# A change to a kernel

A Trainium2 kernel in raw Bass. Each change is traced through the code before it is run; then its result is given, and at the end why.

## The inputs

From the reference program:

~~~python
kernel_name = 'mk_conv_preact_d2_conv_nchw512_e6a6fe'
~~~

The reference program's inputs, by name, type and shape:

~~~text
x: float32 [16, 512, 64, 64]
L0_conv_K_w: float32 [49, 512]
L0_conv_K_b: float32 [49]
L0_conv_conv0_w: float32 [512, 512]
L0_conv_conv0_b: float32 [512]
L0_conv_ln_w: float32 [512, 7, 7]
L0_conv_ln_b: float32 [512, 7, 7]
L0_conv_conv1_w: float32 [512, 512]
L0_conv_conv1_b: float32 [512]
L1_conv_WA: float32 [128, 512]
L1_conv_bA: float32 [128]
L1_conv_WB: float32 [128, 512]
L1_conv_bB: float32 [128]
L1_conv_WV: float32 [128, 512]
L1_conv_bV: float32 [128]
L1_conv_WR: float32 [512, 128]
L1_conv_bR: float32 [512]
~~~

## The kernel

This version passes the check below. Parts that the changes do not touch are left out, as marked.

~~~python
from contextlib import ExitStack
import concourse.bass as bass
from concourse import mybir
F32 = mybir.dt.float32
F16 = mybir.dt.float16
ALU = mybir.AluOpType
ACT = mybir.ActivationFunctionType
AX = mybir.AxisListType
P = 128
B, C, H, W = 16, 512, 64, 64
HW = H * W
CT = C // P
K = 7
KK = K * K
S = 4
PHASES = S * S
A = H // S
PIX = A * A
PHASED = PHASES * 2 * PIX
CHUNK = 512
CHUNKS = HW // CHUNK
GC = P // PHASES
PC = 2 * GC
PAIRS = C // PC
PPT = P // PC
BATCH = 4
NT = HW // P
R = 3
SROW = 16
RCOL = 3 * S
FPAD = 436
RROW = 2 * R * S * SROW
TOEP = 2 * R * R * P
BUILDS = R * S
ROW_BLOCKS = (1, 0, 2)
assert RROW + (S - 1) * (SROW + 1) <= FPAD
GROUP = C // 32
MID = C // 4
QKV = 3 * MID
EPS = 1e-5
K_SCALE = 256.0
W_SCALE = 32.0
X_RING, T_RING, Y_RING, B_RING = 4, 2, 2, 4
OUTS = CT * CHUNKS
O_RING, O_LEAD = 8, 4
POOL_VU = 6
FETCHES = (CT * PHASES - POOL_VU, CT * PHASES)
RAW_SLOTS = 6
NR = 4
LAG = 3
AHEAD = 2 * CT
class Chain:
    def __init__(self, eng, sem, per_image):
        self.eng, self.sem, self.per, self.n, self.i = eng, sem, per_image, 0, None
    def after(self, ins):
        self.n += 1
        ins.then_inc(self.sem, 1)
        self.eng.wait_ge(self.sem, self.n if self.i is None else self.base + self.i * self.per + self.n)
    def loop(self, i):
        if self.i is None:
            self.base = self.n
        self.n, self.i = 0, i
    def close(self):
        assert self.n == self.per, self.n
def conv_attention_program(nc, x, KwT, Kb, c0T, c0b, lnw, lnb, c1T, c1b, w1T, b1, WRT, bR, out):
    DVE_PER = 59
    with ExitStack() as ctx:
        def sb(name, shape, dt):
            return ctx.enter_context(nc.sbuf_tensor(name, shape, dt))
        def sem(name):
            return ctx.enter_context(nc.semaphore(name))
        X = sb("X", [P, CT, HW], F32)
        N = sb("N", [P, CT, PHASED], F16)
        YN = sb("YN", [P, HW], F32)
        CW = YN[:, :].rearrange("p (l t o) -> p l t o", l=2, t=CT)
        V = YN[:, :]
        XS = sb("XS", [P, 2 * X_RING * 2 * PIX], F16)
        XT = XS[:, 0:NR * 2 * C].rearrange("p (r n) -> p r n", r=NR)
        GT = XS[:, 0:2 * C].bitcast(F32)
        GD = XS[:, 2 * C:2 * C + 2 * MID].bitcast(F32)
        RAW = sb("RAW", [P, 2, 2 * BATCH, RROW], F16)
        TW = sb("TW", [P, T_RING, 2 * TOEP], F16)
        YS = sb("YS", [P, Y_RING, CHUNK], F32)
        raw = RAW[:, :, :, :].rearrange("p a b c -> p (a b c)")
        assert RAW_SLOTS * CHUNK * 2 <= 4 * BATCH * RROW
        STG = [raw[:, k * 2 * CHUNK:(k + 1) * 2 * CHUNK].bitcast(F32) for k in range(RAW_SLOTS)] + [
            XS[:, k * 2 * CHUNK:(k + 1) * 2 * CHUNK].bitcast(F32) for k in (2, 3)]
        FR = sb("FR", [P, CT, FPAD], F16)
        FRD = nc.dram_tensor("filters", [C, FPAD], F16)
        filters = FRD.ap().rearrange("(t p) n -> p t n", p=P)
        X1D = nc.dram_tensor("layer0", [C, HW], F32)
        layer0 = X1D.ap().rearrange("(t p) n -> p t n", p=P)
        arena = TW[:, :, :].rearrange("p a b -> p (a b)")
        LGf = arena[:, 0:2 * NT * KK].bitcast(F32)
        LG = LGf.rearrange("p (n k) -> p n k", k=KK)
        EX = arena[:, 2 * NT * KK:4 * NT * KK].rearrange("p (n h k) -> p n h k", h=2, k=KK)
        TB = arena[:, 0:NR * 2 * QKV].bitcast(F32).rearrange("p (r n) -> p r n", r=NR)
        AE = arena[:, NR * 2 * QKV:NR * 4 * QKV].bitcast(F32).rearrange("p (r n) -> p r n", r=NR)
        tail = max(4 * NT * KK, NR * 4 * QKV)
        assert tail + 4 * CHUNK <= T_RING * 2 * TOEP and Y_RING == 2 and NR == 4
        XN = [YS[:, 0, :], YS[:, 1, :],
# ... lines 102 to 104 left out
        WR = sb("WR", [P, C], F32)
        LW, LB = sb("LW", [P, CT, KK], F32), sb("LB", [P, CT, KK], F32)
        KB = sb("KB", [P, KK], F32)
        B1 = sb("B1", [P, QKV], F32)
        C0B, C1B, RB = sb("C0B", [P, CT], F32), sb("C1B", [P, CT], F32), sb("RB", [P, CT], F32)
        ID = sb("ID", [P, P], F32)
        IDh = sb("IDh", [P, P], F16)
        GM = sb("GM", [P, P], F32)
        ONE = sb("ONE", [P, P], F32)
        MK = sb("MK", [P, GC * S], F16)
        F0, F1 = sb("F0", [P, CT, KK], F32), sb("F1", [P, CT, KK], F32)
        ST = sb("ST", [P, CT, 8, 6], F32)
        MV = sb("MV", [P, CT, 2], F32)
        NS = sb("NS", [P, 6, CT], F32)
        NRM = sb("NRM", [P, 2, CT], F32)
        MX4 = sb("MX4", [P, 4, KK], F32)
        MX, MC, DG = sb("MX", [P, KK], F32), sb("MC", [P, 1], F32), sb("DG", [P, KK], F32)
        SE, RD = sb("SE", [P, KK], F32), sb("RD", [P, KK], F32)
        SC, RSC = sb("SC", [P, CT], F32), sb("RSC", [P, CT], F32)
        NM, SS, RR = (sb(n, [P, NR, 2], F32) for n in ("NM", "SS", "RR"))
        bank = [ctx.enter_context(nc.psum_tensor(f"bank{k}", [P, 512], F32)) for k in range(8)]
        half = [b[:, :].bitcast(F16) for b in bank]
        weights_in = sem("weights_in")
        turnstile = sem("turnstile")
# ... lines 129 to 135 left out
        rr_ready = sem("rr_ready")
        dve = sem("dve")
        stats = sem("stats")
        stats_pe = sem("stats_pe")
        stats_in = sem("stats_in")
        var_ready, root_ready = sem("var_ready"), sem("root_ready")
        norm_ready = sem("norm_ready")
        xn_ready, hi_ready, lo_ready = sem("xn_ready"), sem("hi_ready"), sem("lo_ready")
        lg_done, lg_read = sem("lg_done"), sem("lg_read")
        mx_part = sem("mx_part")
        mx_in, mx_pe = sem("mx_in"), sem("mx_pe")
        lg_shifted, e_ready, eh_ready, el_ready = (sem(n) for n in ("lg_shifted", "e_ready", "eh_ready", "el_ready"))
        t_done = sem("t_done")
        t_read = [sem("t_read_even"), sem("t_read_odd")]
        filters_done = sem("filters_done")
        f_in, f_pe = sem("f_in"), sem("f_pe")
        fr_ready = sem("fr_ready")
        fr_stored = sem("fr_stored")
        xs_in = [sem(f"xs_in{k}") for k in range(X_RING)]
        raw_in = [sem(f"raw_in{k}") for k in range(2)]
        raw_pool_in = sem("raw_pool_in")
        toep_ready = sem("toep_ready")
        conv_done = sem("conv_done")
        ys_ready = sem("ys_ready")
        y_in = [sem(f"y_in{k}") for k in range(Y_RING)]
        x1_added = sem("x1_added")
        ab_done, tb_ready, nm_ready, exp_done = (sem(n) for n in ("ab_done", "tb_ready", "nm_ready", "exp_done"))
        a_scaled, v_scaled = sem("a_scaled"), sem("v_scaled")
        gd_done, v_done, v_read = sem("gd_done"), sem("v_done"), sem("v_read")
        gt_in, gt_pe = sem("gt_in"), sem("gt_pe")
        o_done, o_added = sem("o_done"), sem("o_added")
        block = ctx.enter_context(nc.Block())
        def apart(eng):
            eng.sem_inc(turnstile, 1)
        def rows(t, k):
            half, u = divmod(k, S)
            return bass.AP(X, t * HW + (half * H // 2 + u) * W, [[CT * HW, P], [S * W, A // 2], [1, W]])
        def by_column(v):
            return v.rearrange("p (n v) -> p v n", v=S)
        def phased(t, k, lo):
            half, u = divmod(k, S)
            return bass.AP(N, t * PHASED + (u * 2 + lo) * PIX + half * P, [[CT * PHASED, P], [S * 2 * PIX, S], [1, P]])
        def pixels(t, nt, lo):
            half, u, v = nt // 16, nt // 4 % 4, nt % 4
            at = t * PHASED + ((v * S + u) * 2 + lo) * PIX + half * P
            return bass.AP(N, at, [[CT * PHASED, P], [1, P]])
        KTf = YN[:, 0:CT * KK].rearrange("p (t k) -> p t k", t=CT)
        W1f = YN[:, CT * KK:CT * (KK + QKV)].rearrange("p (t k) -> p t k", t=CT)
        def shifted(b, vu):
            v, u = divmod(vu, S)
            return (bass.AP(RAW, (vu * 2 + b % 2) * 2 * BATCH * RROW,
                            [[PHASES * 4 * BATCH * RROW, GC], [RROW, 2 * BATCH], [1, RROW]]),
                    bass.AP(FRD, b * BATCH * PC * FPAD + v * SROW + u, [[FPAD, GC], [GC * FPAD, 2 * BATCH], [1, RROW]]))
        @block.sync
        def _(sp):
            loads = [(KTf, KwT), (W1f, w1T), (WR[:, :], WRT), (LW[:, :, :], lnw), (LB[:, :, :], lnb),
                     (C0B[:, :], c0b), (C1B[:, :], c1b), (RB[:, :], bR),
                     (KB[:, :], Kb.partition_broadcast(P)), (B1[:, :], b1.partition_broadcast(P))]
            for dst, src in loads:
                sp.dma_start(dst, src).then_inc(weights_in, 16)
            def load(i, h):
                for t in range(CT):
                    src = x[bass.ds(i, 1), t * P:(t + 1) * P, h * (HW // 2):(h + 1) * (HW // 2)]
                    sp.dma_start(X[:, t, h * (HW // 2):(h + 1) * (HW // 2)],
                                 src.rearrange("o c n -> (o c) n")).then_inc(x_in[t][h], 16)
            def fetch(i, k):
                t, j = divmod(k, CHUNKS)
                sp.wait_ge(out_stored[k % O_RING], (i * (OUTS // O_RING) + k // O_RING + 1) * 16)
                sp.dma_start(STG[k % O_RING], layer0[:, t, j * CHUNK:(j + 1) * CHUNK]
                             ).then_inc(x1_in[k % O_RING], 16)
            def keep(i, t):
                sp.wait_ge(x1_added, (i * CT + t + 2) * 16)
                sp.dma_start(layer0[:, t, :], X[:, t, :]).then_inc(x1_stored, 16)
            for r in range(O_RING):
                sp.sem_inc(out_stored[r], 16)
            for h in range(2):
                load(0, h)
            sp.wait_ge(weights_split, 1)
            def image(i, more):
                sp.wait_ge(o_done, (i + 1) * OUTS)
                sp.dma_start(CW[:, 0, :, :], c0T).then_inc(cw_in, 16)
                sp.dma_start(CW[:, 1, :, :], c1T).then_inc(cw_in, 16)
                sp.wait_ge(filters_done, i * NT + NT)
                apart(sp)
                def fetch_filters(b):
                    if b == 0:
                        sp.wait_ge(fr_ready, i + 1)
                        sp.dma_start(filters, FR[:, :, :]).then_inc(fr_stored, 16)
                        sp.wait_ge(fr_stored, (i + 1) * 16)
                    if b >= 2:
                        sp.wait_ge(toep_ready, i * PAIRS * BUILDS + ((b - 1) * BATCH + T_RING) * BUILDS)
                    if b == 0:
                        for r in range(RAW_SLOTS):
                            sp.wait_ge(out_stored[r], (i * (OUTS // O_RING) + 1) * 16)
                            apart(sp)
                    apart(sp)
                    for vu in range(PHASES - POOL_VU if b == 0 else PHASES):
                        sp.dma_start(*shifted(b, vu)).then_inc(raw_in[b % 2], 16)
                for k in range(PAIRS):
                    t, q = divmod(k, PPT)
                    sp.wait_ge(conv_done, i * PAIRS + k + 1)
                    for h in range(2):
                        xo, first = (2 * (q % X_RING) + h) * 2 * PIX, q * PC + h * GC
                        sp.dma_start(XS[:, xo:xo + 2 * PIX], bass.AP(N, t * PHASED + first * CT * PHASED,
# ... lines 240 to 244 left out
                    if k % 4 == 1 and k > 4:
                        fetch_filters(k // 4 + 1) if k // 4 + 1 < 2 * CT else None
                    if k >= PPT and k % PPT == 7:
                        keep(i, k // PPT - 1)
                keep(i, CT - 1)
                sp.wait_ge(x1_stored, (i + 1) * CT * 16)
                apart(sp)
                for k in range(O_RING):
                    fetch(i, k)
# ... lines 254 to 264 left out
            with sp.Fori(0, B - 1) as i:
                image(i, True)
            image(B - 1, False)
            for r in range(O_RING):
                sp.wait_ge(out_stored[r], (B * (OUTS // O_RING) + 1) * 16)
        @block.gpsimd
        def _(pool):
            n = 0
            def put(ins):
                nonlocal n
                n += 1
                ins.then_inc(pool_const, 1)
                pool.wait_ge(pool_const, n)
            put(pool.memset(ID[:, :], 0.0))
            put(pool.affine_select(out=ID[:, :], in_=ID[:, :], compare_op=ALU.not_equal, fill=1.0, base=0,
                                   pattern=[[-1, P]], channel_multiplier=1))
            put(pool.tensor_copy(IDh[:, :], ID[:, :]))
            put(pool.memset(ONE[:, :], 1.0))
            for m, size, wide, value in ((GM, GROUP, GROUP, 1.0 / GROUP), (MK, PHASES, S, 1.0)):
                v = m[:, :].rearrange("p (a b) -> p a b", b=wide)
                put(pool.memset(m[:, :], value))
                put(pool.affine_select(out=v, in_=v, compare_op=ALU.is_ge, fill=0.0, base=0,
                                       pattern=[[-size, P // size], [0, wide]], channel_multiplier=1))
                put(pool.affine_select(out=v, in_=v, compare_op=ALU.is_ge, fill=0.0, base=size - 1,
                                       pattern=[[size, P // size], [0, wide]], channel_multiplier=-1))
            put(pool.memset(FR[:, :, :], 0.0))
            assert n == POOL_CONST
            def split(i, layer, k):
                ph, t = divmod(k, CT)
                pool.wait_ge(lo_ready, (i * 2 + layer) * 32 + k + 1)
                apart(pool)
                o = XN[k % NR].rearrange("p (a w) -> p a w", w=W)
                pool.tensor_scalar(o, rows(t, ph), NRM[:, 0, t:t + 1], NRM[:, 1, t:t + 1],
                                   ALU.mult, ALU.add).then_inc(xn_ready, 1)
            def scaled(i, nt):
                s = nt % NR
                pool.wait_ge(rr_ready, i * NT + nt + 1)
                apart(pool)
                pool.tensor_scalar(AE[:, s, 2 * MID:], AE[:, s, 2 * MID:], RR[:, s, 1:2], None, ALU.mult).then_inc(v_scaled, 1)
            def split_image(i):
                pool.wait_ge(norm_ready, i * 2 + 1)
                for k in range(OUTS):
                    split(i, 0, k)
            def image(i, more):
                pool.wait_ge(fr_stored, (i + 1) * 16)
                for r in range(RAW_SLOTS // 2):
                    apart(pool)
                    pool.wait_ge(out_stored[r], (i * (OUTS // O_RING) + 1) * 16)
                apart(pool)
                for vu in range(PHASES - POOL_VU, PHASES):
                    pool.dma_start(*shifted(0, vu)).then_inc(raw_pool_in, 16)
                pool.wait_ge(norm_ready, i * 2 + 2)
                for k in range(AHEAD + 2):
                    split(i, 1, k)
# ... lines 319 to 331 left out
        def _(act):
# ... lines 333 to 336 left out
            def root(k):
                act.wait_ge(var_ready, k)
                act.activation(NS[:, 3, :], NS[:, 2, :], ACT.Sqrt).then_inc(root_ready, 1)
            def split(i, layer, k):
                ph, t = divmod(k, CT)
                act.wait_ge(xn_ready, (i * 2 + layer) * 32 + k + 1)
                act.activation(phased(t, ph, 0), by_column(XN[k % NR]), ACT.Copy).then_inc(hi_ready, 1)
            def transposed(i, nt):
                act.wait_ge(t_done, i * NT + nt + 1)
                if nt >= NR:
                    act.wait_ge(filters_done, i * NT + nt - NR + 1)
                if nt == 2:
                    act.wait_ge(out_stored[6], (i * (OUTS // O_RING) + 1) * 16)
                act.activation(XT[:, nt % NR, :], half[T_BANK[nt % NR]], ACT.Copy).then_inc(t_read[0], 1)
            def split_image(i):
                root(i * 3 + 1)
                for k in range(OUTS):
                    split(i, 0, k)
            def image(i, more):
# ... lines 356 to 366 left out
                with act.Fori(0, CT) as t:
                    for q in range(PPT):
# ... lines 369 to 371 left out
                        act.wait_ge(y_in[s], (i * 16 + t * 4 + q // 2 + 1) * 32)
                        act.activation(YS[:, s, :], bank[q % B_RING][:, :], ACT.Copy).then_inc(ys_ready, 1)
                        act.wait_ge(ys_ready, c + 1 + B_RING)
                        if q == 0:
# ... lines 376 to 382 left out
                def a_scale(nt):
                    s = nt % NR
                    act.wait_ge(rr_ready, i * NT + nt + 1)
                    act.activation(AE[:, s, 0:MID], TB[:, s, 0:MID], ACT.Copy, scale=RR[:, s, 0:1]).then_inc(a_scaled, 1)
                def v_out(q):
                    act.wait_ge(v_done, i * NT + 4 * q + 4)
                    half_, u = divmod(q, S)
                    act.activation(bass.AP(YN, (half_ * H // 2 + u) * W, [[HW, P], [1, S], [S * W, A // 2], [S, A]]),
                                   bank[5 + q % 2][:, :].rearrange("p (v a b) -> p v a b", v=S, b=A),
                                   ACT.Copy).then_inc(v_read, 1)
                for nt in range(NT):
# ... lines 394 to 412 left out
            with act.Fori(0, B - 1) as i:
                image(i, True)
            image(B - 1, False)
        @block.vector
        def _(v):
            ch = Chain(v, dve, DVE_PER)
            v.sem_inc(lo_ready, NR)
            v.sem_inc(x1_added, 16)
            v.sem_inc(o_added, OUTS)
            v.sem_inc(toep_ready, BUILDS * T_RING)
            v.wait_ge(weights_in, 16 * 10)
            for f, h, l, s in ((KTf, KTh, KTl, K_SCALE), (W1f, W1h, W1l, W_SCALE)):
                ch.after(v.tensor_scalar(h[:, :, :], f, s, None, ALU.mult))
                last = v.scalar_tensor_tensor(out=l[:, :, :], in0=f, scalar=s, in1=h[:, :, :],
                                              op0=ALU.mult, op1=ALU.subtract)
                ch.after(last)
            v.sem_inc(weights_split, 1)
            def norm(i, k, n):
                v.sem_inc(stats_in, 1)
                v.wait_ge(stats_pe, i * 6 + 2 * k + 1)
                gm, df, va, ro, y0, tt = (NS[:, j, 0:n] for j in range(6))
                avg = 1.0 if n > 1 else 1.0 / P
                ch.after(v.tensor_scalar(gm, bank[7][:, 0:n], avg, None, ALU.mult))
                ch.after(v.tensor_tensor(df, MV[:, 0:n, 0], gm, ALU.subtract))
                ch.after(v.tensor_tensor(df, df, df, ALU.mult))
                ch.after(v.tensor_tensor(df, df, MV[:, 0:n, 1], ALU.add))
                v.sem_inc(stats_in, 1)
                v.wait_ge(stats_pe, i * 6 + 2 * k + 2)
                v.tensor_scalar(va, bank[7][:, 0:n], avg, EPS, ALU.mult, ALU.add).then_inc(var_ready, 1)
                v.wait_ge(root_ready, i * 3 + k + 1)
                ch.after(v.reciprocal(y0, ro))
                ch.after(v.tensor_tensor(tt, y0, y0, ALU.mult))
                ch.after(v.tensor_tensor(tt, tt, va, ALU.mult))
                ch.after(v.tensor_scalar(tt, tt, -0.5, 1.5, ALU.mult, ALU.add))
                ch.after(v.tensor_tensor(NRM[:, 0, 0:n], y0, tt, ALU.mult))
                ch.after(v.scalar_tensor_tensor(out=NRM[:, 1, 0:n], in0=gm, scalar=-1.0, in1=NRM[:, 0, 0:n],
                                                op0=ALU.mult, op1=ALU.mult))
            def split(i, layer, k):
                ph, t = divmod(k, CT)
                v.wait_ge(hi_ready, (i * 2 + layer) * 32 + k + 1)
                v.tensor_tensor(phased(t, ph, 1), by_column(XN[k % NR]), phased(t, ph, 0),
                                ALU.subtract).then_inc(lo_ready, 1)
            def logits(i, j):
                v.wait_ge(lg_done, i * 4 + j + 1)
                v.scalar_tensor_tensor(
                    out=LG[:, j * 8:(j + 1) * 8, :], in0=bank[j % 2][:, 0:8 * KK].rearrange("p (n k) -> p n k", k=KK),
                    scalar=1.0 / K_SCALE, in1=KB[:, :].unsqueeze(1).to_broadcast([P, 8, KK]),
                    op0=ALU.mult, op1=ALU.add).then_inc(lg_read, 1)
                v.wait_ge(lg_read, i * 4 + j + 1)
                v.tensor_reduce(MX4[:, j, :], LG[:, j * 8:(j + 1) * 8, :].rearrange("p n k -> p k n"), AX.X,
                                ALU.max).then_inc(mx_part, 1)
            def wide(ap2, n):
                return ap2.unsqueeze(2).to_broadcast([P, CT, n])
            def transposed(i, nt):
                v.wait_ge(t_done, i * NT + nt + 1)
                if nt >= NR:
                    v.wait_ge(filters_done, i * NT + nt - NR + 1)
                if nt == 3:
                    v.wait_ge(out_stored[7], (i * (OUTS // O_RING) + 1) * 16)
                v.tensor_copy(XT[:, nt % NR, :], half[T_BANK[nt % NR]]).then_inc(t_read[1], 1)
            def measure_x(i, t, k):
                if k % 4 == 0:
                    v.wait_ge(x_in[t][k // 4], (i + 1) * 16)
                v.bn_stats(ST[:, t, k, :], X[:, t, k * 512:(k + 1) * 512]).then_inc(stats, 1)
            def norm_image(i):
                v.wait_ge(stats, i * 64 + 32)
                for t in range(CT):
                    apart(v)
                    ch.after(v.bn_aggr(MV[:, t, :], ST[:, t, :, :]))
                norm(i, 0, CT)
                v.sem_inc(norm_ready, 1)
            def split_image(i, add_out):
                for ph in range(CHUNKS):
                    for t in range(CT):
                        add_out(ph * CT + t)
                        split(i, 0, ph * CT + t)
                    if ph % 2 == 0 and ph >= 2:
                        logits(i, ph // 2 - 1)
                logits(i, 3)
            def image(i, more):
                ch.loop(i)
                v.wait_ge(mx_part, i * 4 + 4)
                ch.after(v.tensor_reduce(MX[:, :], MX4[:, :, :].rearrange("p n k -> p k n"), AX.X, ALU.max))
                v.sem_inc(mx_in, 1)
                transposed(i, 1)
                v.wait_ge(mx_pe, i * 3 + 1)
                ch.after(v.tensor_reduce(MC[0:KK, :], bank[5][0:KK, 0:P], AX.X, ALU.max))
                ch.after(v.tensor_scalar(DG[0:KK, :], ID[0:KK, 0:KK], MC[0:KK, :], None, ALU.mult))
                v.sem_inc(mx_in, 1)
                v.wait_ge(mx_pe, i * 3 + 2)
                for j in range(5):
                    at = slice(j * 8, (j + 1) * 8)
                    if j < 4:
                        v.tensor_tensor(LG[:, at, :], LG[:, at, :], bank[5][:, 0:KK].unsqueeze(1).to_broadcast([P, 8, KK]),
                                        ALU.subtract).then_inc(lg_shifted, 1)
                    if j >= 1:
                        at = slice((j - 1) * 8, j * 8)
                        v.wait_ge(eh_ready, i * 4 + j)
                        v.tensor_tensor(EX[:, at, 1, :], LG[:, at, :], EX[:, at, 0, :], ALU.subtract).then_inc(el_ready, 1)
                    if j == 2:
                        transposed(i, 3)
                ch.after(v.tensor_reduce(SE[:, :], LG.rearrange("p n k -> p k n"), AX.X, ALU.add))
                v.sem_inc(mx_in, 1)
                for nt in range(5, NT, 2):
                    transposed(i, nt)
                v.wait_ge(mx_pe, i * 3 + 3)
                ch.after(v.reciprocal(RD[:, :], bank[5][:, 0:KK]))
                v.wait_ge(filters_done, (i + 1) * NT)
                acc = bank[4][:, 0:CT * KK].rearrange("p (t k) -> p t k", k=KK)
                ch.after(v.tensor_tensor(F0[:, :, :], acc, RD[:, :].unsqueeze(1).to_broadcast([P, CT, KK]), ALU.mult))
                v.sem_inc(f_in, 1)
                v.wait_ge(f_pe, i * 2 + 1)
                proj = bank[6][:, 0:CT * KK].rearrange("p (t k) -> p t k", k=KK)
                ch.after(v.tensor_tensor(F1[:, :, :], proj, wide(C0B[:, :], KK), ALU.add))
                ch.after(v.bn_stats(ST[:, 0, 0, :], F1[:, :, :].rearrange("p t k -> p (t k)")))
                apart(v)
                ch.after(v.bn_aggr(MV[:, 0, :], ST[:, 0, 0, :]))
                norm(i, 1, 1)
                ch.after(v.tensor_scalar(F1[:, :, :], F1[:, :, :], NRM[:, 0, 0:1], NRM[:, 1, 0:1], ALU.mult, ALU.add))
                ch.after(v.tensor_tensor(F1[:, :, :], F1[:, :, :], LW[:, :, :], ALU.mult))
                ch.after(v.tensor_tensor(F1[:, :, :], F1[:, :, :], LB[:, :, :], ALU.add))
                ch.after(v.tensor_scalar(F0[:, :, :], F1[:, :, :], 0.0, None, ALU.max))
                v.sem_inc(f_in, 1)
                v.wait_ge(f_pe, i * 2 + 2)
                ch.after(v.tensor_tensor(F1[:, :, :], proj, wide(C1B[:, :], KK), ALU.add))
                ch.after(v.tensor_reduce(SC[:, :], F1[:, :, :], AX.X, ALU.max, apply_absolute_value=True))
                ch.after(v.tensor_scalar(SC[:, :], SC[:, :], 1e-30, None, ALU.max))
                ch.after(v.reciprocal(RSC[:, :], SC[:, :]))
                ch.after(v.tensor_tensor(F1[:, :, :], F1[:, :, :], wide(RSC[:, :], KK), ALU.mult))
                cell = [bass.AP(FR, (h * RCOL + 4) * SROW + 4, [[CT * FPAD, P], [FPAD, CT], [SROW, K], [1, K]])
                        for h in range(2)]
                taps = F1[:, :, :].rearrange("p t (a b) -> p t b a", a=K)
                ch.after(v.tensor_copy(cell[0], taps))
                v.tensor_tensor(cell[1], taps, cell[0], ALU.subtract).then_inc(fr_ready, 1)
                def build(k):
                    b = k // BATCH
                    v.wait_ge(raw_in[b % 2], (i * FETCHES[b % 2] + (b // 2 + 1) * PHASES - (0 if b % 2 else POOL_VU)) * 16)
                    if b == 0:
                        v.wait_ge(raw_pool_in, (i + 1) * POOL_VU * 16)
                    v.wait_ge(conv_done, i * PAIRS + k - T_RING + 1 + X_RING)
                    for e in ROW_BLOCKS:
                        for j in range(S):
                            out_ = bass.AP(TW, (k % T_RING) * 2 * TOEP + e * 4 * R * P + j * S,
                                           [[T_RING * 2 * TOEP, P], [P, 4 * R], [PHASES, GC], [1, S]])
                            raw = bass.AP(RAW, (b % 2 * BATCH + k % BATCH) * 2 * RROW + j * SROW + e * S,
                                          [[4 * BATCH * RROW, P], [S * SROW, 4 * R], [0, GC], [1, S]])
                            mask = bass.AP(MK, 0, [[GC * S, P], [0, 4 * R], [S, GC], [1, S]])
                            v.tensor_tensor(out_, raw, mask, ALU.mult).then_inc(toep_ready, 1)
                def add(t, us):
                    for u in us:
                        for j in range(S):
                            xv = bass.AP(X, t * HW + (S - 1 - u) * W + S - 1 - j, [[CT * HW, P], [S * W, A], [S, A]])
                            yv = bass.AP(YN, (j * S + u) * PIX, [[HW, P], [A, A], [1, A]])
                            v.scalar_tensor_tensor(out=xv, in0=yv, scalar=SC[:, t:t + 1], in1=xv,
                                                   op0=ALU.mult, op1=ALU.add).then_inc(x1_added, 1)
                def y_whole(t):
                    for s in range(Y_RING):
                        v.wait_ge(y_in[s], (i * 16 + t * 4 + 5) * 32)
                def measure(t, ks):
                    v.wait_ge(x1_added, (i * CT + t + 2) * 16)
                    for k in ks:
                        v.bn_stats(ST[:, t, k, :], X[:, t, k * 512:(k + 1) * 512]).then_inc(stats, 1)
                for t in range(CT):
                    for q in range(PPT):
                        build(t * PPT + q)
                        if t and q == 2:
                            y_whole(t - 1)
                            add(t - 1, range(2))
                        if t and q == 3:
                            add(t - 1, range(2, 4))
                        if t and q in (4, 5):
                            measure(t - 1, range(4 * (q - 4), 4 * (q - 3)))
                y_whole(CT - 1)
                add(CT - 1, range(4))
                measure(CT - 1, range(8))
                v.wait_ge(stats, i * 64 + 64)
                for t in range(CT):
                    apart(v)
                    ch.after(v.bn_aggr(MV[:, t, :], ST[:, t, :, :]))
                norm(i, 2, CT)
                v.sem_inc(norm_ready, 1)
                for k in range(AHEAD):
                    split(i, 1, k)
                def sums(nt):
                    s = nt % NR
                    v.wait_ge(exp_done, (i * NT + nt + 1) * 2)
                    v.reciprocal(RR[:, s, :], SS[:, s, :]).then_inc(rr_ready, 1)
                measures = [(t, 4 * h + k) for h in range(2) for t in range(CT) for k in range(4)] if more else []
                for nt in range(NT):
                    s = nt % NR
                    v.wait_ge(ab_done, i * NT + nt + 1)
                    if nt >= NR:
                        v.wait_ge(a_scaled, i * NT + nt - NR + 1)
                    v.scalar_tensor_tensor(out=TB[:, s, :], in0=bank[s][:, 0:QKV], scalar=1.0 / W_SCALE, in1=B1[:, :],
                                           op0=ALU.mult, op1=ALU.add).then_inc(tb_ready, 1)
                    v.wait_ge(tb_ready, i * NT + nt + 1)
                    v.tensor_reduce(NM[:, s, :], TB[:, s, MID:].rearrange("p (m k) -> p m k", m=2), AX.X, ALU.max,
                                    negate=True).then_inc(nm_ready, 1)
                    if AHEAD + nt < CT * CHUNKS:
                        split(i, 1, AHEAD + nt)
# ... lines 613 to 618 left out
                v.wait_ge(gd_done, i * NT + NT)
                ch.after(v.tensor_copy(GD, bank[4][:, 0:MID]))
                v.sem_inc(gt_in, 1)
                v.wait_ge(gt_pe, i + 1)
                ch.after(v.tensor_copy(GT, bank[7][:, :]))
                v.sem_inc(gt_in, 1)
                for at in measures:
                    measure_x(i + 1, *at)
                def add_out(k):
                    r = k % O_RING
                    v.wait_ge(x1_in[r], (i * (OUTS // O_RING) + k // O_RING + 1) * 16)
                    v.wait_ge(o_done, (i + 1) * OUTS + k + 1)
                    v.scalar_tensor_tensor(out=STG[r], in0=bank[O_BANK[k % 4]][:, :],
                                           scalar=RB[:, k // CHUNKS:k // CHUNKS + 1], in1=STG[r], op0=ALU.add,
                                           op1=ALU.add).then_inc(o_added, 1)
                if more:
                    norm_image(i + 1)
                    split_image(i + 1, add_out)
                    ch.close()
                else:
                    for k in range(OUTS):
                        add_out(k)
# ... lines 641 to 644 left out
            norm_image(0)
            split_image(0, lambda k: None)
            with v.Fori(0, B - 1) as i:
                image(i, True)
            image(B - 1, False)
        @block.tensor
        def _(pe):
            pe.wait_ge(pool_const, POOL_CONST)
            pe.wait_ge(weights_split, 1)
            pe.sem_inc(conv_done, X_RING)
            pe.sem_inc(o_done, OUTS)
            def average(i, k, m, n):
                for j in range(2):
                    pe.wait_ge(stats_in, i * 6 + 2 * k + j + 1)
                    rhs = MV[:, 0:n, 0] if j == 0 else NS[:, 1, 0:n]
                    pe.matmul(bank[7][:, 0:n], m[:, :], rhs, start=True, stop=True).then_inc(stats_pe, 1)
            def logits_image(i, product):
                average(i, 0, GM, CT)
                for nt in range(NT):
                    j, k = divmod(nt, 8)
                    if nt % 4 == 0:
                        for n in range(4):
                            product(nt + n + len(O_BANK))
                        pe.wait_ge(lo_ready, i * 64 + nt + 4 + NR)
                    if k == 0 and j >= 2:
                        pe.wait_ge(lg_read, i * 4 + j - 1)
                    o = bank[j % 2][:, k * KK:(k + 1) * KK]
                    for t in range(CT):
                        for lo, wt in ((0, KTh), (0, KTl), (1, KTh)):
                            mm = pe.matmul(o, pixels(t, nt, lo), wt[:, t, :],
                                           start=(t == 0 and lo == 0 and wt is KTh), stop=(t == CT - 1 and lo == 1))
                    if k == 7:
                        mm.then_inc(lg_done, 1)
            def image(i, more):
                pe.wait_ge(o_added, (i + 1) * OUTS)
                def turn(nt):
                    if nt in (2, 3):
                        pe.wait_ge(lg_read, i * 4 + nt + 1)
                    if nt >= NR:
                        pe.wait_ge(t_read[nt % 2], i * (NT // 2) + nt // 2 - 1)
                    for t in range(CT):
                        for lo in range(2):
                            a = (t * 2 + lo) * P
                            mm = pe.transpose(half[T_BANK[nt % NR]][:, a:a + P], pixels(t, nt, lo), IDh[:, :])
                    mm.then_inc(t_done, 1)
                for nt in range(NR - 1):
                    turn(nt)
                pe.wait_ge(mx_in, i * 3 + 1)
                apart(pe)
                pe.transpose(bank[5][0:KK, 0:P], MX[:, :], ID[:, :]).then_inc(mx_pe, 1)
                pe.wait_ge(mx_in, i * 3 + 2)
                pe.matmul(bank[5][:, 0:KK], ONE[0:KK, :], DG[0:KK, :], start=True, stop=True).then_inc(mx_pe, 1)
                for nt in range(NT):
                    if nt % 8 == 0:
                        pe.wait_ge(el_ready, i * 4 + nt // 8 + 1)
                    pe.wait_ge(t_read[nt % 2], i * (NT // 2) + nt // 2 + 1)
                    for t in range(CT):
                        for lo, e in ((0, 0), (0, 1), (1, 0)):
                            a = (t * 2 + lo) * P
                            mm = pe.matmul(bank[4][:, t * KK:(t + 1) * KK], XT[:, nt % NR, a:a + P], EX[:, nt, e, :],
                                           start=(nt == 0 and t == 0 and lo == 0 and e == 0), stop=(nt == NT - 1 and lo == 1),
                                           skip_group_check=True)
                    mm.then_inc(filters_done, 1)
                    if nt + NR - 1 < NT:
                        turn(nt + NR - 1)
                pe.wait_ge(mx_in, i * 3 + 3)
                pe.matmul(bank[5][:, 0:KK], ONE[:, :], SE[:, :], start=True, stop=True).then_inc(mx_pe, 1)
                pe.wait_ge(cw_in, (i + 1) * 32)
                for layer in range(2):
                    pe.wait_ge(f_in, i * 2 + layer + 1)
                    for o in range(CT):
                        for t in range(CT):
                            mm = pe.matmul(bank[6][:, o * KK:(o + 1) * KK], CW[:, layer, t, o * P:(o + 1) * P],
                                           F0[:, t, :], start=(t == 0), stop=(t == CT - 1))
                    mm.then_inc(f_pe, 1)
                    if layer == 0:
                        average(i, 1, ONE, 1)
                with pe.Fori(0, CT) as t:
                    for q in range(PPT):
# ... lines 724 to 726 left out
                        for h in range(2):
                            blocks = [(e, f) for e in ROW_BLOCKS for f in (1, 0, 2)]
                            for n, (e, f) in enumerate(blocks):
# ... lines 730 to 732 left out
                                na, nb = A - abs(e - 1), A - abs(f - 1)
                                o = bass.AP(bank[q % B_RING], h * PIX + a0 * A + b0, [[512, P], [A, na], [1, nb]])
                                for wl, xl in ((0, 0), (0, 1), (1, 0)):
                                    at = (q % T_RING) * 2 * TOEP + (((e * 2 + h) * 2 + wl) * R + f) * P
# ... lines 737 to 743 left out
                def attend(nt):
                    s, q = nt % NR, nt // 4
                    pe.wait_ge(a_scaled, i * NT + nt + 1)
                    pe.wait_ge(v_scaled, i * NT + nt + 1)
                    pe.matmul(bank[4][:, 0:MID], AE[:, s, 0:MID], AE[:, s, MID:2 * MID], start=(nt == 0),
                              stop=(nt == NT - 1)).then_inc(gd_done, 1)
                    if nt % 4 == 0 and q >= 2:
                        pe.wait_ge(v_read, i * 8 + q - 1)
                    pe.transpose(bank[5 + q % 2][:, (nt % 4) * P:(nt % 4 + 1) * P], AE[:, s, 2 * MID:],
                                 ID[:, :]).then_inc(v_done, 1)
# ... lines 754 to 767 left out
                pe.wait_ge(gt_in, i * 2 + 1)
                pe.matmul(bank[7][:, :], GD, WR[:, :], start=True, stop=True).then_inc(gt_pe, 1)
                pe.wait_ge(gt_in, i * 2 + 2)
                pe.wait_ge(v_read, i * 8 + 8)
                def product(k):
                    if k >= OUTS:
                        return
                    t, j = divmod(k, CHUNKS)
                    if k >= len(O_BANK):
                        pe.wait_ge(o_added, (i + 1) * OUTS + k - len(O_BANK) + 1)
                    pe.matmul(bank[O_BANK[k % 4]][:, :], GT[:, t * P:(t + 1) * P], V[:, j * CHUNK:(j + 1) * CHUNK],
                              start=True, stop=True).then_inc(o_done, 1)
                for k in range(len(O_BANK)):
                    product(k)
# ... lines 782 to 790 left out
POOL_CONST = 4 + 6 + 1
O_BANK = (2, 3, 5, 6)
T_BANK = (2, 3, 0, 1)
def kernel(**inputs):
# ... lines 795 to 797 left out
    def a(name):
        return np.asarray(inputs[name])
    def tiled(m):
        m = m.reshape(CT, P, -1)
        return np.ascontiguousarray(m.transpose(1, 0, 2))
    def columns(b):
        return np.ascontiguousarray(b.reshape(CT, P).T)
# ... lines 805 to 821 left out
    args = [nc.dram_tensor(n, v.shape, mybir.dt.from_np(v.dtype), kind="ExternalInput").ap() for n, v in arrays.items()]
    args.append(nc.dram_tensor("out", (B, C, HW), F32, kind="ExternalOutput").ap())
# ... lines 824 to 827 left out
~~~

## The check

Each version is built for the chip and then run in the instruction-level simulator with its race detector on. The run must end, and the outputs must be finite and agree with the reference within bounds. A version can fail by a data race, a semaphore race, a deadlock, NaN or inf, wrong values, a read of memory that it has not written, or a refusal by the build. The simulator fills memory that was never written with NaN and refuses most reads of bytes that still belong to an earlier tile. The race detector takes semaphore waits and drains, with what follows from them, as order. Queue order serves between TensorE's matmuls and transposes, except in the row-tile case below; on another engine it does not order a compute instruction's write after an earlier compute instruction's read, whatever the distance. It also counts as data races, when nothing orders them, two engines on one PSUM bank and 32-partition quadrant, reads included; two matmuls from different row tiles of one tiling mode into one bank and quadrant; and two Pool instructions in which different Q7 cores both read or both write the same 16 partitions, the cores being counted from each operand's start partition. A wait on an engine's compute instruction covers its earlier compute instructions. Most reads of SBUF or PSUM bytes last written under another tensor's name are refused, padding included.

## Change 1, to the kernel above

~~~diff
--- before.py
+++ after.py
@@ -53,9 +53,13 @@
     def __init__(self, eng, sem, per_image):
         self.eng, self.sem, self.per, self.n, self.i = eng, sem, per_image, 0, None
     def after(self, ins):
+        self.step(ins)
+        self.eng.wait_ge(self.sem, self.count())
+    def count(self):
+        return self.n if self.i is None else self.base + self.i * self.per + self.n
+    def step(self, ins):
         self.n += 1
         ins.then_inc(self.sem, 1)
-        self.eng.wait_ge(self.sem, self.n if self.i is None else self.base + self.i * self.per + self.n)
     def loop(self, i):
         if self.i is None:
             self.base = self.n
@@ -63,7 +67,7 @@
     def close(self):
         assert self.n == self.per, self.n
 def conv_attention_program(nc, x, KwT, Kb, c0T, c0b, lnw, lnb, c1T, c1b, w1T, b1, WRT, bR, out):
-    DVE_PER = 59
+    DVE_PER = 51
     with ExitStack() as ctx:
         def sb(name, shape, dt):
             return ctx.enter_context(nc.sbuf_tensor(name, shape, dt))
@@ -151,6 +155,7 @@
         f_in, f_pe = sem("f_in"), sem("f_pe")
         fr_ready = sem("fr_ready")
         fr_stored = sem("fr_stored")
+        fr_rest_stored = sem("fr_rest_stored")
         xs_in = [sem(f"xs_in{k}") for k in range(X_RING)]
         raw_in = [sem(f"raw_in{k}") for k in range(2)]
         raw_pool_in = sem("raw_pool_in")
@@ -220,10 +225,13 @@
                 def fetch_filters(b):
                     if b == 0:
                         sp.wait_ge(fr_ready, i + 1)
-                        sp.dma_start(filters, FR[:, :, :]).then_inc(fr_stored, 16)
+                        sp.dma_start(filters[:, 0:1, :], FR[:, 0:1, :]).then_inc(fr_stored, 16)
+                        sp.dma_start(filters[:, 1:, :], FR[:, 1:, :]).then_inc(fr_rest_stored, 16)
                         sp.wait_ge(fr_stored, (i + 1) * 16)
                     if b >= 2:
                         sp.wait_ge(toep_ready, i * PAIRS * BUILDS + ((b - 1) * BATCH + T_RING) * BUILDS)
+                    if b == 2:
+                        sp.wait_ge(fr_rest_stored, (i + 1) * 16)
                     if b == 0:
                         for r in range(RAW_SLOTS):
                             sp.wait_ge(out_stored[r], (i * (OUTS // O_RING) + 1) * 16)
@@ -427,26 +435,36 @@
                                               op0=ALU.mult, op1=ALU.subtract)
                 ch.after(last)
             v.sem_inc(weights_split, 1)
-            def norm(i, k, n):
+            gm, df, va, ro, y0, tt = (NS[:, j, :] for j in range(6))
+            def means(i, k, n, avg):
                 v.sem_inc(stats_in, 1)
                 v.wait_ge(stats_pe, i * 6 + 2 * k + 1)
-                gm, df, va, ro, y0, tt = (NS[:, j, 0:n] for j in range(6))
-                avg = 1.0 if n > 1 else 1.0 / P
-                ch.after(v.tensor_scalar(gm, bank[7][:, 0:n], avg, None, ALU.mult))
-                ch.after(v.tensor_tensor(df, MV[:, 0:n, 0], gm, ALU.subtract))
-                ch.after(v.tensor_tensor(df, df, df, ALU.mult))
-                ch.after(v.tensor_tensor(df, df, MV[:, 0:n, 1], ALU.add))
+                mean = bank[7][:, 0:n]
+                ch.step(v.tensor_scalar(gm[:, 0:n], mean, avg, None, ALU.mult))
+                ch.after(v.scalar_tensor_tensor(out=df[:, 0:n], in0=mean, scalar=avg, in1=MV[:, 0:n, 0],
+                                                op0=ALU.mult, op1=ALU.subtract))
+                ch.after(v.tensor_tensor(df[:, 0:n], df[:, 0:n], df[:, 0:n], ALU.mult))
                 v.sem_inc(stats_in, 1)
+            def inverse_root(i, k, n, avg):
                 v.wait_ge(stats_pe, i * 6 + 2 * k + 2)
-                v.tensor_scalar(va, bank[7][:, 0:n], avg, EPS, ALU.mult, ALU.add).then_inc(var_ready, 1)
+                v.tensor_scalar(va[:, 0:n], bank[7][:, CT:CT + n], avg, EPS, ALU.mult, ALU.add).then_inc(var_ready, 1)
                 v.wait_ge(root_ready, i * 3 + k + 1)
-                ch.after(v.reciprocal(y0, ro))
-                ch.after(v.tensor_tensor(tt, y0, y0, ALU.mult))
-                ch.after(v.tensor_tensor(tt, tt, va, ALU.mult))
-                ch.after(v.tensor_scalar(tt, tt, -0.5, 1.5, ALU.mult, ALU.add))
-                ch.after(v.tensor_tensor(NRM[:, 0, 0:n], y0, tt, ALU.mult))
-                ch.after(v.scalar_tensor_tensor(out=NRM[:, 1, 0:n], in0=gm, scalar=-1.0, in1=NRM[:, 0, 0:n],
+                ch.after(v.reciprocal(y0[:, 0:n], ro[:, 0:n]))
+                ch.after(v.scalar_tensor_tensor(out=tt[:, 0:n], in0=y0[:, 0:n], scalar=-0.5, in1=y0[:, 0:n],
                                                 op0=ALU.mult, op1=ALU.mult))
+                ch.after(v.tensor_tensor(tt[:, 0:n], tt[:, 0:n], va[:, 0:n], ALU.mult))
+                ch.after(v.scalar_tensor_tensor(out=NRM[:, 0, 0:n], in0=tt[:, 0:n], scalar=1.5, in1=y0[:, 0:n],
+                                                op0=ALU.add, op1=ALU.mult))
+            def norm(i, k):
+                apart(v)
+                for t in range(CT):
+                    ch.step(v.bn_aggr(MV[:, t, :], ST[:, t, :, :]))
+                v.wait_ge(dve, ch.count())
+                means(i, k, CT, 1.0)
+                inverse_root(i, k, CT, 1.0)
+                ch.after(v.scalar_tensor_tensor(out=NRM[:, 1, :], in0=gm, scalar=-1.0, in1=NRM[:, 0, :],
+                                                op0=ALU.mult, op1=ALU.mult))
+                v.sem_inc(norm_ready, 1)
             def split(i, layer, k):
                 ph, t = divmod(k, CT)
                 v.wait_ge(hi_ready, (i * 2 + layer) * 32 + k + 1)
@@ -476,11 +494,7 @@
                 v.bn_stats(ST[:, t, k, :], X[:, t, k * 512:(k + 1) * 512]).then_inc(stats, 1)
             def norm_image(i):
                 v.wait_ge(stats, i * 64 + 32)
-                for t in range(CT):
-                    apart(v)
-                    ch.after(v.bn_aggr(MV[:, t, :], ST[:, t, :, :]))
-                norm(i, 0, CT)
-                v.sem_inc(norm_ready, 1)
+                norm(i, 0)
             def split_image(i, add_out):
                 for ph in range(CHUNKS):
                     for t in range(CT):
@@ -527,10 +541,12 @@
                 ch.after(v.bn_stats(ST[:, 0, 0, :], F1[:, :, :].rearrange("p t k -> p (t k)")))
                 apart(v)
                 ch.after(v.bn_aggr(MV[:, 0, :], ST[:, 0, 0, :]))
-                norm(i, 1, 1)
-                ch.after(v.tensor_scalar(F1[:, :, :], F1[:, :, :], NRM[:, 0, 0:1], NRM[:, 1, 0:1], ALU.mult, ALU.add))
-                ch.after(v.tensor_tensor(F1[:, :, :], F1[:, :, :], LW[:, :, :], ALU.mult))
-                ch.after(v.tensor_tensor(F1[:, :, :], F1[:, :, :], LB[:, :, :], ALU.add))
+                means(i, 1, 1, 1.0 / P)
+                ch.after(v.scalar_tensor_tensor(out=F1[:, :, :], in0=F1[:, :, :], scalar=gm[:, 0:1], in1=LW[:, :, :],
+                                                op0=ALU.subtract, op1=ALU.mult))
+                inverse_root(i, 1, 1, 1.0 / P)
+                ch.after(v.scalar_tensor_tensor(out=F1[:, :, :], in0=F1[:, :, :], scalar=NRM[:, 0, 0:1],
+                                                in1=LB[:, :, :], op0=ALU.mult, op1=ALU.add))
                 ch.after(v.tensor_scalar(F0[:, :, :], F1[:, :, :], 0.0, None, ALU.max))
                 v.sem_inc(f_in, 1)
                 v.wait_ge(f_pe, i * 2 + 2)
@@ -538,12 +554,12 @@
                 ch.after(v.tensor_reduce(SC[:, :], F1[:, :, :], AX.X, ALU.max, apply_absolute_value=True))
                 ch.after(v.tensor_scalar(SC[:, :], SC[:, :], 1e-30, None, ALU.max))
                 ch.after(v.reciprocal(RSC[:, :], SC[:, :]))
-                ch.after(v.tensor_tensor(F1[:, :, :], F1[:, :, :], wide(RSC[:, :], KK), ALU.mult))
                 cell = [bass.AP(FR, (h * RCOL + 4) * SROW + 4, [[CT * FPAD, P], [FPAD, CT], [SROW, K], [1, K]])
                         for h in range(2)]
                 taps = F1[:, :, :].rearrange("p t (a b) -> p t b a", a=K)
-                ch.after(v.tensor_copy(cell[0], taps))
-                v.tensor_tensor(cell[1], taps, cell[0], ALU.subtract).then_inc(fr_ready, 1)
+                ch.step(v.tensor_tensor(cell[0], taps, RSC[:, :].unsqueeze(2).unsqueeze(3).to_broadcast([P, CT, K, K]), ALU.mult))
+                ch.after(v.tensor_tensor(F0[:, :, :], F1[:, :, :], wide(RSC[:, :], KK), ALU.mult))
+                v.tensor_tensor(cell[1], F0[:, :, :].rearrange("p t (a b) -> p t b a", a=K), cell[0], ALU.subtract).then_inc(fr_ready, 1)
                 def build(k):
                     b = k // BATCH
                     v.wait_ge(raw_in[b % 2], (i * FETCHES[b % 2] + (b // 2 + 1) * PHASES - (0 if b % 2 else POOL_VU)) * 16)
@@ -586,11 +602,7 @@
                 add(CT - 1, range(4))
                 measure(CT - 1, range(8))
                 v.wait_ge(stats, i * 64 + 64)
-                for t in range(CT):
-                    apart(v)
-                    ch.after(v.bn_aggr(MV[:, t, :], ST[:, t, :, :]))
-                norm(i, 2, CT)
-                v.sem_inc(norm_ready, 1)
+                norm(i, 2)
                 for k in range(AHEAD):
                     split(i, 1, k)
                 def sums(nt):
@@ -654,10 +666,13 @@
             pe.sem_inc(conv_done, X_RING)
             pe.sem_inc(o_done, OUTS)
             def average(i, k, m, n):
-                for j in range(2):
-                    pe.wait_ge(stats_in, i * 6 + 2 * k + j + 1)
-                    rhs = MV[:, 0:n, 0] if j == 0 else NS[:, 1, 0:n]
-                    pe.matmul(bank[7][:, 0:n], m[:, :], rhs, start=True, stop=True).then_inc(stats_pe, 1)
+                pe.wait_ge(stats_in, i * 6 + 2 * k + 1)
+                pe.matmul(bank[7][:, CT:CT + n], m[:, :], MV[:, 0:n, 1], start=True, stop=False, skip_group_check=True)
+                pe.matmul(bank[7][:, 0:n], m[:, :], MV[:, 0:n, 0], start=False, stop=True,
+                          skip_group_check=True).then_inc(stats_pe, 1)
+                pe.wait_ge(stats_in, i * 6 + 2 * k + 2)
+                pe.matmul(bank[7][:, CT:CT + n], m[:, :], NS[:, 1, 0:n], start=False, stop=True,
+                          skip_group_check=True).then_inc(stats_pe, 1)
             def logits_image(i, product):
                 average(i, 0, GM, CT)
                 for nt in range(NT):
~~~

### Trace

1. The hunks in order.
 - Chain: `after` is split into `step` (count and increment) and `count` (the wait value).
 - `DVE_PER` goes from 59 to 51.
 - New semaphore `fr_rest_stored`.
 - SP: the store of FR to `filters` becomes two DMAs, t=0 on `fr_stored` and t=1..3 on `fr_rest_stored`, with a wait on the latter at b == 2.
 - DVE `norm` becomes `means`, `inverse_root` and `norm`, over NS, MV, NRM and bank 7.
 - `norm_image` and the k=2 site call the new `norm`, and four `bn_aggr` run without waits between them.
 - The k=1 normalisation of F1 is rewritten with gm, LW and LB.
 - FR cells: cell[0] is written from F1 times RSC, and F0 holds the scaled fp32 taps.
 - PE `average`: three matmuls into two column ranges of bank 7.

2. Chain count. Does `assert self.n == self.per` hold?
 - From `ch.loop`: MX, MC, DG, SE, RD, F0, F1, bn_stats, bn_aggr give 9.
 - `means` adds gm, df, df squared: 12. F1 gives 13. `inverse_root` adds four: 17. F1 with LB 18, F0 19.
 - Second projection: F1 20, SC 21, SC 22, RSC 23, cell[0] 24, scaled F0 25.
 - `norm(i, 2)`: 4 + 3 + 4 + 1 = 12, giving 37. GD 38, GT 39. `norm_image(i + 1)` adds 12: 51.
 - This equals `DVE_PER = 51`. The prologue has 4 + 12 = 16, taken as `base` by the first `loop`. The old list counted the same way gives 59, so the hidden lines add no chain step in the old version, and the diff touches none of them.

3. `step` without a wait: can a dependent instruction run early?
 - `ch.step(gm)` precedes the df instruction, which reads bank 7 and MV but not gm. The wait after df covers gm, because a wait on a compute instruction covers earlier compute instructions of its engine.
 - The four `bn_aggr` write distinct `MV[:, t, :]` and read distinct ST parts, and `v.wait_ge(dve, ch.count())` follows before `stats_in` is raised.
 - cell[0] and scaled F0 both read F1 and RSC and write FR and F0. The `after` on F0 covers both before cell[1] reads them.
 - The removed `apart(v)` calls stood between a wait and a `bn_aggr`. The one wait left in front, on `stats`, still has `apart(v)` after it.

4. PSUM bits in `average`. Values for n = 4:
 - First matmul: columns 4:8, `start=True`. The Trainium skill's PSUM page says this clears the bits of the whole 2 KiB bank in the written quadrants, then writes and sets columns 4:8.
 - Second matmul: columns 0:4, `start=False`. Those bits are clear, so old data or NaN from the GT product is overwritten, not added to.
 - Third matmul: columns 4:8, `start=False`. The bits are set, so m·df² is added to m·var. That linear sum equals the old m·(var + df²).
 - For n = 1 the ranges are 4:5 and 0:1, likewise disjoint. M is 128, so all four quadrants are cleared.
 - Could another matmul with start hit bank 7 between the second and the third? PE runs them consecutively inside `average`, with only a wait between. The printed other writer of bank 7 is the GT product, elsewhere in PE order.
 - `stop=False` on the first leaves a group open when DVE reads columns 0:4. All three matmuls carry `skip_group_check=True`, and a synchronised read in the middle of a group is allowed by that page.

5. Bank 7 between engines.
 - DVE waits `stats_pe` at 6i+2k+1, which the second matmul raises and which covers the first. It reads columns 0:n in gm and df.
 - The df wait and the df² wait precede the second `stats_in` increment, and PE waits for that before writing 4:4+n.
 - `va` reads `bank[7][:, CT:CT + n]` after 6i+2k+2. The next PE write of the bank follows a later `stats_in` or `gt_in`, raised after later chain waits that cover `va`.
 - Each site still raises `stats_in` twice and `average` still raises `stats_pe` twice. The k=2 call is in left-out lines; the signature `average(i, k, m, n)` is unchanged.

6. MV and NS hazards. MV column 1 is now read by PE, at the first `stats_in`. MV was complete: `norm` waits on the chain first, and at k=1 `ch.after(bn_aggr)` does. MV is rewritten only after `stats_pe` has been awaited. The act `root` still reads all of `NS[:, 2, :]`; at k=1 columns 1..3 hold values from the earlier norm, and the prologue norm with n=4 wrote them first. `ro` is read after `root_ready`.

7. Arithmetic.
 - df = avg·mean − MV mean has its sign flipped, then is squared.
 - tt = −0.5·y0·y0, times va, then NRM0 = (tt + 1.5)·y0: the same Newton step as before.
 - At k=1, avg is 1/P with ONE in both places. F1 becomes (F1 − gm)·LW, then times NRM0 plus LB, equal to the old expression. `NRM[:, 1]` is no longer written there, and its k=1 consumer is gone.
 - Operands: at most one PSUM input (`mean`) with SBUF MV; the scalar pointers are [P,1].

8. FR cells. in1 is RSC as [P, CT, 1, 1] broadcast to [P, CT, 7, 7], three free dimensions, the same rank as `taps` and `cell[0]`, a rank the old cell[1] instruction used in all three places. cell[0] is fp16 of F1·RSC, and cell[1] is F0 minus that, with F0 viewed through the same `p t b a` order. Does F0 still have readers? `v.wait_ge(f_pe, i * 2 + 2)` shows that layer 1 matmuls have read it. Its next write, in image i+1, follows chain waits covering cell[1].

9. Split store. A batch spans 4·16 = 64 channels, so b = 0 and 1 cover channels 0..127, exactly t = 0.
 - The longest read in a row ends at 51 + 384 = 435, under FPAD 436, so b = 1 ends inside row 127. The rest store begins at row 128: no shared DRAM byte.
 - The pool's `shifted(0, vu)` reads channels 0..63 only, after `fr_stored`.
 - b = 2 starts at channel 128; at k = 5 SP waits `fr_rest_stored` for (i + 1)·16 before issuing it. b = 3..7 come later on SP. The calls for b = 0 and 1 are in left-out lines, and neither needs the rest.
 - No cycle: the rest DMA is issued before any wait on it and depends only on `fr_ready`.

10. Next image. FR cells of image i+1 overwrite bytes the rest DMA of image i read. DVE `build` for b = 2 waits `raw_in[0]`, whose DMAs SP issues after its `fr_rest_stored` wait, so that order reaches DVE. The rest store of image i+1 overwrites `filters` after `fr_ready`, which follows every build and its `raw_in` waits. The next increment of `fr_rest_stored` also comes after SP's previous wait, so no two increments compete.

11. Weighing. Counts, bits and orders close on the printed lines. The riskiest new access is the mean matmul with `start=False` into bank 7 after the GT data; it closes on the first matmul's `start=True` for the whole bank. The next is the late store, closed by `sp.wait_ge(fr_rest_stored, (i + 1) * 16)` at b == 2. What remains open is the left-out lines. The forecast is a pass.

Verdict before the run: it passes the check (chance of passing: 88 in 100).

### Result

The version passed the check.

## Why change 1 passed

A near version failed with a data race:

~~~text
PsumBankConflict: PSUM bank conflict (core 0): DVE READ(bank7) and the earlier PE WRITE(bank7) both use PSUM bank 7, partitions 0-31, and nothing orders them: the earlier instruction is PE instruction #2 and engine DVE is only synchronized with PE instructions through #1.
Prior Instruction I-6441 :  PE Matmult out=[dt.float32@bank7_set+4:[[512, 128], [1, 4]]] in=[dt.float32@MV_set+1:[[8, 128], [2, 4]], dt.float32@GM_set:[[128, 128], [1, 128]]] start_tensor_calc=True stop_tensor_calc=False tile_size=(128, 128) tile_position=(0, 0) 
[cut]
~~~

From that version to this one (the hunks that bear on the fault; one other is left out):

~~~diff
--- before.py
+++ after.py
@@ -441,9 +441,9 @@
                 v.wait_ge(stats_pe, i * 6 + 2 * k + 1)
                 mean = bank[7][:, 0:n]
+                ch.step(v.tensor_scalar(gm[:, 0:n], mean, avg, None, ALU.mult))
                 ch.after(v.scalar_tensor_tensor(out=df[:, 0:n], in0=mean, scalar=avg, in1=MV[:, 0:n, 0],
                                                 op0=ALU.mult, op1=ALU.subtract))
                 ch.after(v.tensor_tensor(df[:, 0:n], df[:, 0:n], df[:, 0:n], ALU.mult))
                 v.sem_inc(stats_in, 1)
-                ch.after(v.tensor_scalar(gm[:, 0:n], mean, avg, None, ALU.mult))
             def inverse_root(i, k, n, avg):
                 v.wait_ge(stats_pe, i * 6 + 2 * k + 2)
@@ -668,8 +668,10 @@
             def average(i, k, m, n):
                 pe.wait_ge(stats_in, i * 6 + 2 * k + 1)
-                pe.matmul(bank[7][:, 0:n], m[:, :], MV[:, 0:n, 0], start=True, stop=True).then_inc(stats_pe, 1)
-                pe.matmul(bank[7][:, CT:CT + n], m[:, :], MV[:, 0:n, 1], start=True, stop=False)
+                pe.matmul(bank[7][:, CT:CT + n], m[:, :], MV[:, 0:n, 1], start=True, stop=False, skip_group_check=True)
+                pe.matmul(bank[7][:, 0:n], m[:, :], MV[:, 0:n, 0], start=False, stop=True,
+                          skip_group_check=True).then_inc(stats_pe, 1)
                 pe.wait_ge(stats_in, i * 6 + 2 * k + 2)
-                pe.matmul(bank[7][:, CT:CT + n], m[:, :], NS[:, 1, 0:n], start=False, stop=True).then_inc(stats_pe, 1)
+                pe.matmul(bank[7][:, CT:CT + n], m[:, :], NS[:, 1, 0:n], start=False, stop=True,
+                          skip_group_check=True).then_inc(stats_pe, 1)
             def logits_image(i, product):
                 average(i, 0, GM, CT)
~~~

The place most likely to break is bank 7 in `average`: two matmuls now write it before DVE reads the mean. The increment stands on the second, `pe.matmul(bank[7][:, 0:n], m[:, :], MV[:, 0:n, 0], start=False, stop=True, ...).then_inc(stats_pe, 1)`. DVE's wait for 6i+2k+1 therefore covers both writes.

In the near version the mean matmul came first and carried the increment, and the `CT:CT + n` matmul followed with none. The message names that write (`bank7_set+4`, input `MV_set+1`) as PE instruction #2, while DVE is synchronized only through #1. The DVE read is not printed; it is likely the df instruction. Disjoint columns do not help: the rule, stated by the check and by the Trainium skill's PSUM page, goes by bank and 32-partition quadrant.

The near version also read `mean` for gm after `v.sem_inc(stats_in, 1)`, with PE free to issue the third matmul into the bank; that pair alone was not run. Now gm and df both read before the increment, and the chain waits cover them.

The new order keeps the sums right: `start=True` on columns 4:8 clears the bank's bits, the mean overwrites columns 0:4, and the third matmul adds onto columns 4:8.

On a chip. No chip run of this version is shown, and a pass in the simulator leaves that open.

The trace in hindsight. The forecast was right. Step 5 decided it: the second matmul raises `stats_pe`, its completion covers the first, and the df and df² waits precede the second `stats_in`. Step 4 settles the accumulation bits.

The recount agrees: 39 chain steps before `norm_image`, 51 with it, 16 in the prologue, 59 in the old code.

The pass settles that the unseen calls for k=2 and for filter batches 0 and 1 fit the change in the simulator. Steps 2, 5 and 9 touched those left-out lines.

To carry over. When a change adds a matmul into a PSUM bank that another engine reads, check that the semaphore increment sits on the last matmul before that read, and that every read of the bank completes before the signal that lets the next matmul start, even when the columns are disjoint.
